# A change to a kernel

A Trainium2 kernel in raw Bass. Each change is traced through the code before it is run; then its result is given, and at the end why.

## The inputs

From the reference program:

~~~python
kernel_name = 'mk_decoder_preln_d1_seqx_r8_85ac7c'
~~~

The reference program's inputs, by name, type and shape:

~~~text
x: float32 [4, 256, 128]
ctx_1024: float32 [4, 1601, 128]
mask_Bx1xSxS2_ff0: float32 [4, 1, 256, 1601]
L0_attn_w_qkv: float32 [3072, 128]
L0_attn_w_proj: float32 [128, 1024]
L0_attn_b_proj: float32 [128]
L0_xattn_wo_w: float32 [128, 128]
L0_xattn_wo_b: float32 [128]
L0_ffn_Wgate: float32 [128, 8]
L0_ffn_bgate: float32 [8]
L0_ffn_W1: float32 [8, 128, 256]
L0_ffn_b1: float32 [8, 256]
L0_ffn_W2: float32 [8, 128, 256]
L0_ffn_b2: float32 [8, 256]
L0_ffn_Wg: float32 [8, 256, 256]
L0_ffn_bg: float32 [8, 256]
L0_ffn_Wl: float32 [8, 256, 256]
L0_ffn_bl: float32 [8, 256]
L0_ffn_W3: float32 [8, 256, 128]
L0_ffn_b3: float32 [8, 128]
~~~

## The kernel

This version passes the check below. Parts that the changes do not touch are left out, as marked.

~~~python
import concourse.bass as bass
from concourse import mybir
from contextlib import ExitStack
F32 = mybir.dt.float32
BF16 = mybir.dt.bfloat16
I16 = mybir.dt.int16
I32 = mybir.dt.int32
U32 = mybir.dt.uint32
ALU = mybir.AluOpType
ACT = mybir.ActivationFunctionType
AX = mybir.AxisListType
B, S, D = 4, 256, 128
T = B * S
NT = T // 128
S2 = 1601
KT = (S2 + 127) // 128
KFULL = S2 // 128
KTAIL = S2 - KFULL * 128
H, DH = 16, 64
HP = H // 2
XD = D // H
HG = H // 4
NE, FF = 8, 256
NG = 2 * HG
# ... lines 25 to 29 left out
OUT_TILES = ((0, S // 128), (S // 128, NT - S // 128), (NT - S // 128, NT))
LATER = (S // 128, NT)
FFN_TILES = ((0, NT - S // 128), (NT - S // 128, NT))
# ... lines 33 to 41 left out
DENSE_AT = tuple(range(5, 15))
GROUPS = B * HG
STEPS = KT * GROUPS
PAIRS = STEPS
# ... lines 46 to 48 left out
TAIL_AT = 4
UNITS = tuple(range(TAIL_AT)) + (KT - 1,) + tuple(range(TAIL_AT, KT - 1))
FINISH = (4, 7, 9)
def event_of(n):
    return 2 * (n // 3) + (n % 3 == 2)
EVENTS = event_of(2 * STEPS - 1) + 1
def halves(e):
    return (3 * (e // 2) + 2,) if e % 2 else (3 * (e // 2), 3 * (e // 2) + 1)
def pairs_at(e):
    return range(LEAD + 3 * e // 4, LEAD + 3 * (e + 1) // 4)
def maxima_with(p):
    s, i = divmod(p - KT, KT)
    return s if i == TAIL_AT and 0 <= s < GROUPS else None
def finish_at(e):
    for b in range(B - 1):
        late = e - event_of(2 * KT * HG * (b + 1) - 1)
        if late in FINISH:
            return b, FINISH.index(late)
    return None
def slot_table():
    order = []
    def pair_of_chunks(p):
        if p < PAIRS or maxima_with(p) is not None:
            order.append(("chunks", p))
    for p in range(LEAD):
        pair_of_chunks(p)
    for e in range(EVENTS):
        for p in pairs_at(e):
            pair_of_chunks(p)
        if finish_at(e):
            order.append(("finish",) + finish_at(e))
    order += [("finish", B - 1, piece) for piece in range(3)]
    table = {key: n for n, key in enumerate(order)}
    for s in range(GROUPS):
        table["maxima", s] = table["chunks", KT * (s + 1) + TAIL_AT]
    return table
SLOT = slot_table()
QUERIES_AT = (15, 17, 17)
PROJECT_AT = (2, 3, 4)
# ... lines 88 to 95 stand in the diff
    def step(self, ins):
        self.n += 1
        ins.then_inc(self.sem, 1)
        self.eng.wait_ge(self.sem, self.base + self.n)
    def later(self, ins):
        self.n += 1
        ins.then_inc(self.sem, 1)
    def join(self):
        self.eng.wait_ge(self.sem, self.base + self.n)
    def repetition(self, start, i, steps):
        self.base, self.n = start + i * steps, 0
    def after(self, start, repetitions, steps):
        assert self.n == steps, (self.n, steps)
        self.base, self.n = start + repetitions * steps, 0
def wait(eng, semaphore, value):
    if not isinstance(value, int) or value > 0:
        eng.wait_ge(semaphore, value)
def settle(eng, tally, i):
    if not isinstance(i, int):
        eng.sem_inc(tally, 1)
def batch_of(hp, b, steps):
    n = b + steps
    return (hp, n) if 0 <= n < B else (hp + 1, n - B) if n >= B else (hp - 1, n + B)
def repeat(eng, count, body):
    body(0)
    with eng.Fori(1, count - 1) as i:
        body(i)
    body(count - 1)
def decoder_layer(nc, x, ctx_in, mask, w_qkv, w_proj, b_proj, wo_w, wo_b, Wgate, bgate,
                  W1, b1, W2, b2, Wg, bg, Wl, bl, W3, b3, out):
    stack = ExitStack()
    with stack:
# ... lines 128 to 134 left out
        acc = x_in
# ... lines 136 to 141 left out
        xnT = sb("xnT", [128, T])
        stats = sb("stats", [128, NT, 6])
        meanvar = sb("meanvar", [128, NT, 2])
        var_eps = sb("var_eps", [128, NT])
        std = sb("std", [128, NT])
        rstd = sb("rstd", [128, NT])
# ... lines 148 to 154 left out
        wgate = sb("wgate", [128, NE])
# ... lines 156 to 172 left out
        gate = sb("gate", [128, NT, NE])
# ... lines 174 to 179 left out
        earlier = sb("earlier", [128, 128], BF16)
# ... lines 181 to 196 left out
        region_b = sb("region_b", [128, 2 * S2 + KT * D + KT * VCOLS + HP * S])
# ... lines 198 to 203 left out
        v_next = cut(region_b, KT * D).rearrange("p (t d) -> p t d", t=KT)
        v_aug = cut(region_b, KT * VCOLS).rearrange("p (t c) -> p t c", t=KT)
# ... lines 206 to 208 left out
        raw_0 = cut(q_words, KT * D).rearrange("p (t d) -> p t d", t=KT)
# ... lines 210 to 226 left out
        assert at <= 2 * S2 + KT * D + KT * VCOLS + HP * S
# ... lines 228 to 252 left out
        v_odd = cut(region_p, KT * (H * VW + 32 - VW)).rearrange("p (t c) -> p t c", t=KT)
        xoT = cut(region_p, HG * S).rearrange("p (g q) -> p g q", g=HG)
# ... lines 255 to 291 left out
        pair = [stack.enter_context(nc.psum_tensor(f"pair{i}", [128, 1024], F32)) for i in range(4)]
# ... lines 293 to 310 left out
        shift_loaded = sem("shift_loaded")
# ... lines 312 to 370 left out
        slot_done = sem("slot_done")
# ... lines 372 to 383 left out
        x2_made = sem("x2_made")
        gate_mm = sem("gate_mm")
# ... lines 386 to 398 left out
        copies_made = sem("copies_made")
# ... lines 400 to 419 left out
        w_rows = w_qkv.rearrange("(c h e) d -> e h c d", c=3, h=HP)
        mask_tiles = mask.rearrange("b a (t p) k -> (b a) t p k", p=128)
        CTX_ORDER = (0, 2, 3, 1)
        ctx_home = ((raw_0, raw_0[:, KFULL, :]), (raw_2, tail_2), (raw_3, tail_3), (v_next, v_next[:, KFULL, :]))
        def ctx_load(eng, b, home, signal):
            whole, tail = home
            eng.dma_start(whole[:, 0:KFULL, :],
                          ctx_in[b, 0:KFULL * 128, :].rearrange("(t p) d -> p t d", p=128)).then_inc(signal, 16)
            eng.dma_start(tail[0:KTAIL, :], ctx_in[b, KFULL * 128:S2, :]).then_inc(signal, 16)
        def half_of(h):
            return h // 2, h % 2 * 1024, (1024, S2 - 1024)[h % 2], pair[1 if h < 2 else 2]
        y_tiles = ydisp[0:2 * T, :].rearrange("(k t p) d -> k p t d", k=2, p=128)
        def half_load(eng, half):
            tiles = slice(half * NT // 2, (half + 1) * NT // 2)
            for u in range(RING_Y):
                eng.wait_ge(ydisp_written[u], 16 * len(range(u, NBLK, RING_Y)))
            for k in range(2):
                eng.dma_start(ytok[:, k, tiles, :], y_tiles[k, :, tiles, :]).then_inc(ytok_loaded[half], 16)
        def half_store(eng, half):
            tiles = slice(half * NT // 2, (half + 1) * NT // 2)
            eng.wait_ge(y_added[half], 1)
            eng.dma_start(out_tiles[:, tiles, :], acc[:, tiles, :]).then_inc(out_written, 16)
        def half_add(eng, half, signal):
            tiles = slice(half * NT // 2, (half + 1) * NT // 2)
            eng.wait_ge(ytok_loaded[half], 32)
            eng.wait_ge(acc_made, 1)
            eng.tensor_tensor(acc[:, tiles, :], acc[:, tiles, :], ytok[:, 0, tiles, :], ALU.add).then_inc(signal, 1)
            eng.wait_ge(signal, 1)
            eng.tensor_tensor(acc[:, tiles, :], acc[:, tiles, :], ytok[:, 1, tiles, :], ALU.add).then_inc(y_added[half], 1)
        up_bank = (pair[0][:, 0:512], pair[0][:, 512:1024])
# ... lines 450 to 455 stand in the diff
            return qnat_123.rearrange("p t h (a r) -> p (t h) a r", a=2)[:, :, :, 8 * p:8 * p + 8]
        @block.sync
        def _(sp):
            sp.dma_start(x_in[:, :, :], x_tiles).then_inc(x_loaded, 16)
            sp.dma_start(wnat[:, 0, :, :], w_rows[:, 0, :, :]).then_inc(wnat_loaded[0], 16)
            sp.dma_start(x1[:, :, :].rearrange("p t d -> p (t d)"), w_proj).then_inc(wproj_loaded, 16)
            ctx_load(sp, CTX_ORDER[0], ctx_home[0], ctx_loaded[0])
            for a in range(2):
                sp.dma_start(xo[:, :].rearrange("o (g a e) -> o a g e", g=HG, a=2)[:, a, :, :],
                             wo_w.rearrange("o (a g e) -> o a g e", a=2, g=HG)[:, a, :, :]).then_inc(small_loaded, 16)
            sp.dma_start(bproj_bc[:, :], b_proj.partition_broadcast(128)).then_inc(small_loaded, 16)
            sp.dma_start(wob_bc[:, :], wo_b.partition_broadcast(128)).then_inc(small_loaded, 16)
            sp.dma_start(bgate_bc[:, :], bgate.partition_broadcast(128)).then_inc(small_loaded, 16)
            sp.dma_start(wgate[:, :], Wgate).then_inc(small_loaded, 16)
            sp.dma_start(b3_sb[:, :], b3).then_inc(small_loaded, 16)
            sp.dma_start(wnat[:, 1, :, :], w_rows[:, 1, :, :]).then_inc(wnat_loaded[1], 16)
            for k in range(1, B):
                ctx_load(sp, CTX_ORDER[k], ctx_home[k], ctx_loaded[k])
                sp.dma_start(wnat[:, 2:HP, k - 1, :], w_rows[:, 2:HP, k - 1, :]).then_inc(wnat_loaded[2], 16)
            def image_store(k):
                sp.wait_ge(cast_made, 6 * (k + 1))
                for p, (i, j) in enumerate(PRODUCTS):
                    for a in range(2):
                        sp.dma_start(kimg[CTX_ORDER[k], 64 * a + 8 * p:64 * a + 8 * p + 8, :, :].rearrange("d h k -> h d k"),
                                     kparts[64 * a:64 * a + 64, k % 2, j, :]).then_inc(kimg_written[k % 2], 16)
            def ones_load(u):
                for a in range(2):
                    sp.dma_start(kstack[64 * a + SHIFT:64 * a + SROWS, u, :, :],
                                 ones.unsqueeze(1).broadcast_to([SROWS - SHIFT, HP, S2])).then_inc(ones_loaded, 16)
            for k in range(B):
# ... lines 486 to 492 left out
            def shift_load(s):
                b, g = divmod(s, HG)
                sp.wait_ge(slot_done, SLOT["maxima", s] + 1)
# ... lines 496 to 498 left out
            for s in range(GROUPS):
                shift_load(s)
            sp.wait_ge(mclamp_made, 2 * B)
            for j in range(NBLK):
                if j in (0, AHEAD):
                    part = j // AHEAD
                    sp.wait_ge(table_made, 1 + part)
                    sp.wait_ge(dispatched[part], 32 * (FFN_TILES[part][1] - FFN_TILES[part][0]))
# ... lines 507 to 515 left out
        def _(pool):
# ... lines 517 to 528 left out
            def move_values(nat, home, signal):
                for rows, tiles in ((128, slice(0, KFULL)), (KTAIL, slice(KFULL, KT))):
# ... lines 531 to 546 left out
            def pads_store(first, end):
                pool.dma_start(xdisp[first * 128:end * 128, 0:D + 1].rearrange("(n p) c -> p n c", p=128),
                               pad_row.unsqueeze(1).broadcast_to([128, end - first, D + 1])).then_inc(pads_written, 16)
# ... lines 550 to 590 left out
            def split_maxima(s):
                pool.wait_ge(nmax_made, s + 1)
                if s >= 2:
                    pool.wait_ge(slot_done, SLOT["maxima", s - 2] + 1)
# ... lines 595 to 618 left out
            for k in range(2):
                pool.iota(xrow[:, :, k, D + 1].bitcast(I32), pattern=[[128, NT]], base=k * T, channel_multiplier=1).then_inc(copies_made, 1)
            def experts_load():
                pool.wait_ge(shift_loaded, 32 * (GROUPS - 1))
                last = event_of(2 * KT * HG * (B - 1) - 1)
                pool.wait_ge(st_mm, last + 1)
                pool.wait_ge(xpv_mm, KT * HG * (B - 1))
# ... lines 626 to 632 left out
            for s in range(1, GROUPS):
                split_maxima(s)
                if s == GROUPS - 2:
                    experts_load()
                b, g = divmod(s, HG)
                if 1 <= b < B - 1 and g == 0:
                    pool.wait_ge(st_mm, event_of(2 * KT * HG * b - 1) + 1)
# ... lines 640 to 644 left out
                if b + 1 < B and g == 2:
                    if b:
                        pool.wait_ge(v_loaded, 32 * b)
                        pool.wait_ge(xpv_mm, KT * HG * b)
# ... lines 649 to 652 left out
            def dispatch(part):
                tiles = slice(*FFN_TILES[part])
                pool.wait_ge(xn_made, 4 + part)
                pool.tensor_copy(xrow[:, tiles, 1, 0:D], xrow[:, tiles, 0, 0:D]).then_inc(copies_made, 1)
                pool.wait_ge(copies_made, 3 + part)
                pool.wait_ge(slots_made, 1 + part)
                for t in range(*FFN_TILES[part]):
# ... lines 660 to 672 left out
        def _(pe):
# ... lines 674 to 679 left out
            def ctx_transposes(h):
# ... lines 681 to 684 left out
                elif h:
                    pe.wait_ge(qkv_rounded, 3 * (h - 1) + 3)
                for t in (range(0, 8), range(8, KT))[h % 2]:
# ... lines 688 to 693 left out
            def ctx_subtract(h, i):
                k, first, size, home = half_of(h)
# ... lines 696 to 698 left out
                for c in range(0, size, 512):
                    end = min(c + 512, size)
                    last = pe.matmul(home[:, c:end], negb, kparts[:, k % 2, i, first + c:first + end],
# ... lines 702 to 717 left out
            def project_qk(hp, c):
# ... lines 719 to 726 left out
                for n in range(2):
                    last = pe.matmul(qkv_home(hp, c)[:, n * 512:(n + 1) * 512], wT[:, c * 128:(c + 1) * 128],
                                     xnT[:, n * 512:(n + 1) * 512], start=True, stop=True)
                last.then_inc(qkv_mm, 1)
            def project_v(hp):
                pe.wait_ge(qkv_rounded, 3 * hp + 2 if hp else 1)
                for t in range(NT):
                    last = pe.matmul(qkv_home(hp, 2)[:, t * 128:(t + 1) * 128], xnT[:, t * 128:(t + 1) * 128],
                                     wT[:, 256:384], start=True, stop=True)
                last.then_inc(qkv_mm, 1)
            def dots(hp, b):
# ... lines 738 to 741 left out
                for h in range(2):
                    rows = slice(64 * h, 64 * h + 64)
# ... lines 744 to 789 left out
            def head_pair(hp):
                first, last = hp == 0, hp == HP - 1
                half = hp + 2 if hp + 2 < 2 * B else None
                for b in range(B):
# ... lines 794 to 800 left out
                    if half is not None and b == 2:
                        ctx_transposes(half)
                    if half is not None and b == 3:
                        ctx_subtract(half, 0)
                    if b < 2 and not last:
                        project_qk(hp + 1, b)
                    if (b or not first) and (b != 2 or last):
                        attn_values(*batch_of(hp, b, -1))
                    if half is not None and b == 3:
                        ctx_subtract(half, 1)
# ... lines 811 to 848 left out
            def chunks(p, masked):
                n, s, c, home = SLOT["chunks", p], p // KT, UNITS[p % KT], pair[SLOT["chunks", p] % 2]
                b, g = divmod(s, HG)
# ... lines 852 to 856 left out
                wait(pe, slot_done, n - 1)
# ... lines 858 to 866 left out
                if c < KT - 1:
# ... lines 868 to 879 left out
            def pair_of_chunks(p, masked):
                if p < PAIRS:
                    chunks(p, masked)
                elif maxima_with(p) is not None:
                    wait(pe, slot_done, SLOT["chunks", p] - 1)
                    maxima_T(maxima_with(p), pair[SLOT["chunks", p] % 2]).then_inc(slot_full, 1)
            def tile_scores(e, masked):
                wait(pe, expt_made, e - 1)
                for n in halves(e):
                    s, t = divmod(n // 2, KT)
# ... lines 890 to 893 left out
                for j in range(2):
                    for n in halves(e):
                        (s, t), a = divmod(n // 2, KT), n % 2
                        b, g = divmod(s, HG)
                        rows = 128 if t < KFULL else KTAIL
                        keys = slice(t * 128, t * 128 + rows)
# ... lines 900 to 909 left out
            def tile_values(m):
                s, t = divmod(m, KT)
                b, g = divmod(s, HG)
# ... lines 913 to 917 left out
                pe.wait_ge(expt_made, event_of(2 * m + 1) + 1)
                for j in range(2):
                    for a in range(2):
                        n, h = 2 * m + a, 2 * a + j
                        c, k = VW * (HP * a + 2 * g + j), n % 3 * CHUNK + j * S
                        last = pe.matmul(pair[3][32 * h:32 * h + 32, 512 + s % 2 * S:512 + (s % 2 + 1) * S],
                                         v_heads[b % 2][0:rows, t, c:c + 32], pT[0:rows, n // 3 % 2, k:k + S],
                                         start=(t == 0), stop=(t == KT - 1))
                last.then_inc(xpv_mm, 1)
            def finish_tiles(b, piece, home):
                n = SLOT["finish", b, piece]
                wait(pe, slot_done, n - 1)
                if piece == 0:
                    pe.wait_ge(xoT_made, HG * (b + 1))
                    for t in range(2):
                        for g in range(HG):
# ... lines 934 to 936 left out
                elif piece == 1:
                    pe.wait_ge(slot_done, SLOT["finish", b, 0] + 1)
                    for t in range(2):
                        last = pe.transpose(home[:, t * 128:(t + 1) * 128], cnat[:, t, :], ident[:, :])
                    last.then_inc(slot_full, 1)
                else:
                    pe.wait_ge(slot_done, SLOT["finish", b, 1] + 1)
                    for t in range(2):
                        last = pe.matmul(home[:, t * 128:(t + 1) * 128], cT[:, t * 128:(t + 1) * 128], woT[:, :],
                                         start=True, stop=True)
                    last.then_inc(slot_full, 1)
            def cross_attention(masked):
                for p in range(LEAD):
                    if p in PROJECT_AT:
                        t = 5 + PROJECT_AT.index(p)
                        project_out(1 if t < OUT_TILES[1][1] else 2, (t, t + 1))
                    pair_of_chunks(p, masked)
                    if p in DENSE_AT:
                        dense(pair[3][:, 512:1024])
                    for b in range(1, B):
                        if QUERIES_AT[b - 1] == p:
                            queries_T(b, pair[2 + (b + 1) % 2])
                pe.wait_ge(qstack_made, B)
                tile_scores(0, masked)
                for e in range(EVENTS + 1):
                    if e + 1 < EVENTS:
                        tile_scores(e + 1, masked)
                    for m in range(STEPS):
                        if event_of(2 * m + 1) == e - 1:
                            tile_values(m)
                    if e < EVENTS:
                        for p in pairs_at(e):
                            pair_of_chunks(p, masked)
                        if finish_at(e):
# ... lines 971 to 977 stand in the diff
                    if e == RANK_AT:
                        ranks(0)
                        totals(0)
# ... lines 981 to 987 stand in the diff
                first, end = FFN_TILES[part]
                pe.wait_ge(consts_made, 1)
                pe.wait_ge(member_made, 1 + part)
                bank = rank_bank.rearrange("p (t e) -> p t e", t=NT)
                pe.matmul(bank[:, first:end, :], earlier[:, :], member[:, first:end, :], start=True, stop=True)
                for i in range(end - 1):
                    then = max(first, i + 1)
                    last = pe.matmul(bank[:, then:end, :], all_ones[:, :],
                                     member[:, i, :].unsqueeze(1).broadcast_to([128, end - then, NE]),
                                     start=False, stop=True, skip_group_check=True)
                last.then_inc(rank_mm, 1)
            def totals(part):
                bank, end = total_bank[part], FFN_TILES[part][1]
                for t in range(end):
                    last = pe.matmul(bank, all_ones[:, :], member[:, t, :], start=(t == 0), stop=(t == end - 1))
                last.then_inc(total_mm, 1)
            def biases_T():
                pe.wait_ge(experts_loaded, 16 * 9)
                for f in range(2):
                    last = pe.transpose(bias_bank[:, f * 4 * NE:(f + 1) * 4 * NE], bias_nat[0:4 * NE, f * 128:(f + 1) * 128],
                                        ident[0:4 * NE, 0:4 * NE])
                last.then_inc(bias_rows_T, 1)
            def last_finish():
                finish_tiles(B - 1, 0, pair[2])
                finish_tiles(B - 1, 1, pair[3][:, 0:256])
                biases_T()
                finish_tiles(B - 1, 2, pair[3][:, 256:512])
            pe.wait_ge(flag_made, 1)
            flag = pe.value_load(mask_flag[0:1, :].bitcast(U32))
            with pe.If(flag == 0):
# ... lines 1018 to 1022 left out
            xn_transposes(5, pair[2], FFN_TILES[1])
# ... lines 1024 to 1092 left out
        def _(act):
            def ctx_cast(h, i):
                k, first, size, home = half_of(h)
# ... lines 1096 to 1101 left out
                act.activation(kparts[:, k % 2, i, first:first + size], home[:, 0:size], ACT.Copy).then_inc(cast_made, 1)
            def std_of(n, tiles=(0, NT)):
                act.wait_ge(var_made, n)
                act.activation(std[:, slice(*tiles)], var_eps[:, slice(*tiles)], ACT.Sqrt).then_inc(std_made, 1)
# ... lines 1106 to 1139 left out
            xn_move(1, xnT[:, :], pair[2][:, :])
# ... lines 1141 to 1153 left out
            def head_pair(hp):
                first, last = hp == 0, hp == HP - 1
                half = hp + 2 if hp + 2 < 2 * B else None
                for b in range(B):
# ... lines 1158 to 1160 left out
                    if b or not first:
                        attn_move(*batch_of(hp, b, -1))
                    if half is not None and b == 3:
                        ctx_cast(half, 1)
# ... lines 1165 to 1170 left out
                    if half is not None and b >= 2:
                        ctx_cast(half, 0 if b == 2 else 2)
# ... lines 1173 to 1194 left out
            for t in range(*LATER):
                last = act.activation(xn[:, t, :].rearrange("p (h a d) -> p a h d", a=2, d=XD),
                                      x1[:, t, :].rearrange("p (a h d) -> p a h d", a=2, d=XD),
                                      ACT.Identity, scale=rstd[:, t:t + 1], bias=nbias[:, t:t + 1])
# ... lines 1199 to 1214 left out
            def tile_exp(e):
                first, last = halves(e)[0], halves(e)[-1]
                rows = 128 if first // 2 % KT < KFULL or last // 2 % KT < KFULL else KTAIL
                k, size = first % 3 * CHUNK, CHUNK * (last + 1 - first)
# ... lines 1219 to 1221 left out
                act.activation(pT[0:rows, first // 3 % 2, k:k + size], home[0:rows, 0:size], ACT.Exp).then_inc(expt_made, 1)
            def group_move(s):
                act.wait_ge(xpv_mm, KT * (s + 1))
                if s >= HG:
                    act.wait_ge(slot_full, SLOT["finish", s // HG - 1, 0] + 1)
                act.activation(xoT[:, s % HG, :], pair[3][:, 512 + s % 2 * S:512 + (s % 2 + 1) * S], ACT.Copy).then_inc(xoT_made, 1)
            def weights_exp(part):
                tiles = slice(*FFN_TILES[part])
                act.wait_ge(gdiff_made, 1 + part)
                act.activation(gw[:, tiles, 1], gw[:, tiles, 0], ACT.Exp).then_inc(gexp_made, 1)
            for e in range(EVENTS):
                tile_exp(e)
                for s in range(GROUPS - 1):
                    if e == event_of(2 * KT * (s + 1) - 1) + 1:
                        group_move(s)
                if e == WEIGHTS_AT:
                    weights_exp(0)
                if e == XNT_AT + 2:
                    xn_move(2, xnT[:, 0:128 * FFN_TILES[0][1]], pair[0][:, 0:128 * FFN_TILES[0][1]])
            group_move(GROUPS - 1)
# ... lines 1242 to 1244 left out
            std_of(4, FFN_TILES[1])
            xn_move(3, xnT[:, 128 * FFN_TILES[1][0]:T], pair[2][:, 0:T - 128 * FFN_TILES[1][0]])
# ... lines 1247 to 1261 left out
                               scale=xblk[:, j % RING_X, D:D + 1]).then_inc(yblk_made, 1)
            def stage_up(j):
                if j in (0, AHEAD):
                    act.wait_ge(table_made, 1 + j // AHEAD)
                expert[j] = act.value_load(table[0:1, 1, j:j + 1], min_val=0, max_val=NE - 1)
                wait(act, up_mm, j - 1)
                act.activation(staged[:, j % 2, 0:2 * FF], w12[:, bass.ds(expert[j] * (2 * FF), 2 * FF)],
                               ACT.Copy).then_inc(wup_staged, 1)
            def stage_gl(j):
                wait(act, gl_mm, j - 1)
                act.activation(staged[:, j % 2, 2 * FF:6 * FF], wgl[:, bass.ds(expert[j] * (4 * FF), 4 * FF)],
                               ACT.Copy).then_inc(wgl_staged, 1)
            act.wait_ge(experts_loaded, 16 * 9)
            expert = [None] * NBLK
            stage_up(0)
            block_move(0)
            stage_gl(0)
            for j in range(NBLK + 2):
                if j + 1 < NBLK:
                    block_move(j + 1)
                    stage_up(j + 1)
                if j >= 2:
                    y_move(j - 2)
                if 1 <= j <= NBLK:
                    gate_silu(j - 1)
                if j + 1 < NBLK:
                    stage_gl(j + 1)
            act.wait_ge(comb_T, 1)
            act.activation(combT[:, :, :].rearrange("e t p -> e (t p)"), pair[0][0:NE, :], ACT.Copy).then_inc(combT_made, 1)
            half_load(act, 1)
            half_store(act, 1)
# ... lines 1293 to 1299 stand in the diff
                chain.step(dve.tensor_scalar(root.bitcast(I32), var_eps[:, cut_].bitcast(I32), 1, None, ALU.logical_shift_right))
# ... lines 1301 to 1310 stand in the diff
                chain.step(last)
            def norm_var(tiles):
                for t in range(*tiles):
                    last = dve.bn_aggr(meanvar[:, t, :], stats[:, t, :])
                chain.step(last)
                cut_ = slice(*tiles)
                return dve.tensor_scalar(var_eps[:, cut_], meanvar[:, cut_, 1], LN_EPS, None, ALU.add)
            def norm_apply(n, src, tiles):
                for t in range(*tiles):
                    out_, in_ = xn[:, t, :] if n < 4 else xrow[:, t, 0, 0:D], src[:, t, :]
                    if n == 2:
                        out_, in_ = out_.rearrange("p (h a d) -> p a h d", a=2, d=XD), in_.rearrange("p (a h d) -> p a h d", a=2, d=XD)
                    last = dve.tensor_scalar(out_, in_, meanvar[:, t, 0:1], rstd[:, t:t + 1], ALU.subtract, ALU.mult)
                last.then_inc(xn_made, 1)
            def norm_inverse(root, tiles):
                dve.wait_ge(std_made, root)
                return dve.reciprocal(rstd[:, slice(*tiles)], std[:, slice(*tiles)])
            def layer_norm(n, root, src, tiles=(0, NT), meanwhile=None):
                norm_stats(src, tiles)
                norm_var(tiles).then_inc(var_made, 1)
                if meanwhile:
                    meanwhile()
                chain.step(norm_inverse(root, tiles))
                norm_apply(n, src, tiles)
            def truncate(out_, floor16):
                return dve.scalar_tensor_tensor(out_, floor16, 0.0, floor16, ALU.is_lt, ALU.add)
            dve.wait_ge(x_loaded, 16)
            layer_norm(1, 1, x_in)
            dve.wait_ge(small_loaded, 16 * 7)
            chain.step(dve.tensor_scalar(bproj_fx[:, :], bproj_bc[:, :], FXP * NUDGE, -0.5, ALU.mult, ALU.add))
            def make_qkv(hp, c):
# ... lines 1342 to 1372 left out
            def mask_probe(u, slot, half):
                dve.wait_ge(probe_loaded[slot], 16 * (u + 1) if slot else 16)
                keys = slice(0, S2 // 2) if half == 0 else slice(S2 // 2, S2)
                home = mask_hi[:, bass.ds(2 * u + half, 1)] if slot and not isinstance(u, int) else mask_hi[:, 2 * u + half:2 * u + half + 1]
# ... lines 1377 to 1381 left out
            def head_pair(hp):
                chain.repetition(start, hp, steps)
                first, last = (isinstance(hp, int) and hp == end for end in (0, HP - 1))
                for b in range(B):
# ... lines 1386 to 1394 left out
                    if b or not first:
# ... lines 1396 to 1401 left out
                    if b == 0 and not first:
                        make_qkv(hp, 2)
                    if b >= 2 and not first and not last:
# ... lines 1405 to 1407 left out
                    if b == 2 and last:
                        for half in range(2):
                            mask_probe(HP - 2, 1, half)
            repeat(dve, HP, head_pair)
            chain.after(start, HP, steps)
            def out_floor(c):
                first, end = OUT_TILES[c]
                floor16 = qkv16[:, 0, 128 * first:128 * end].rearrange("p (t d) -> p t d", t=end - first)
                dve.wait_ge(proj_mm, c + 1)
                dve.scalar_tensor_tensor(floor16, out_home[c].rearrange("p (t d) -> p t d", t=end - first), NUDGE,
                                         bproj_fx[:, :].unsqueeze(1).broadcast_to([128, end - first, D]),
                                         ALU.mult, ALU.add).then_inc(out_moved, 1)
            def out_add(tiles, number):
                first, end = tiles
                cut_ = slice(first, end)
                floor16 = qkv16[:, 0, 128 * first:128 * end].rearrange("p (t d) -> p t d", t=end - first)
                chain.step(truncate(xn[:, cut_, :], floor16))
                dve.scalar_tensor_tensor(x1[:, cut_, :], xn[:, cut_, :], 1.0 / FXP, x_in[:, cut_, :], ALU.mult,
                                         ALU.add).then_inc(x1_made, 1)
                dve.wait_ge(x1_made, number)
            def out_first():
                tiles = slice(*OUT_TILES[0])
# ... lines 1430 to 1447 left out
            def out_later(p):
                if p == OUT_AT:
# ... lines 1450 to 1453 left out
                    norm_stats(x1, LATER)
                if p == VAR_AT:
                    norm_var(LATER).then_inc(var_made, 1)
                if p == ROOT_AT:
                    chain.step(norm_inverse(3, LATER))
                    dve.scalar_tensor_tensor(nbias[:, slice(*LATER)], meanvar[:, slice(*LATER), 0], -1.0, rstd[:, slice(*LATER)],
                                             ALU.mult, ALU.mult).then_inc(rstd_made, 1)
            out_first()
            def chunk_maxima(p):
                n, s, c = SLOT["chunks", p], p // KT, UNITS[p % KT]
# ... lines 1464 to 1468 left out
                if c < KT - 1:
# ... lines 1470 to 1475 left out
                last.then_inc(slot_done, 1)
                if p % KT == KT - 1:
                    dve.wait_ge(slot_done, n + 1)
                    wait(dve, nparts_made, s - 1)
                    dve.tensor_reduce(nmax[:, s % 2, :], smax[:, s % 2, :, :], AX.X, ALU.max, negate=True).then_inc(nmax_made, 1)
            def maxima_move(s, home):
                wait(dve, shift_loaded, 32 * (s - 1))
                return dve.tensor_copy(nmT[:, s % 2, :], maxima_in(home))
            def pair_of_chunks(p):
                if p < PAIRS:
                    chunk_maxima(p)
                elif maxima_with(p) is not None:
                    dve.wait_ge(slot_full, SLOT["chunks", p] + 1)
                    maxima_move(maxima_with(p), pair[SLOT["chunks", p] % 2]).then_inc(slot_done, 1)
            def finish_tiles(b, piece, home):
                n = SLOT["finish", b, piece]
                if piece == 0:
                    dve.wait_ge(slot_full, n + 1)
                    heads = home[:, :].rearrange("p (t h c) -> p t h c", t=2, h=H)
                    chain.step(dve.reciprocal(rsum_x[:, :, :], heads[:, :, :, XD]))
                    dve.tensor_tensor(cnat.rearrange("p t (h c) -> p t h c", h=H), heads[:, :, :, 0:XD],
                                      rsum_x[:, :, :].unsqueeze(3).broadcast_to([128, 2, H, XD]), ALU.mult).then_inc(slot_done, 1)
                elif piece == 1:
                    dve.wait_ge(slot_full, n + 1)
                    dve.tensor_copy(cT, home[:, 0:S]).then_inc(slot_done, 1)
                else:
                    dve.wait_ge(slot_full, n + 1)
                    wait(dve, x2_made, b)
                    dve.tensor_tensor(xo2, home[:, 0:S].rearrange("p (t d) -> p t d", t=2),
                                      wob_bc[:, :].unsqueeze(1).broadcast_to([128, 2, D]), ALU.add).then_inc(slot_done, 1)
                    dve.wait_ge(slot_done, n + 1)
                    dve.scalar_tensor_tensor(acc[:, 2 * b:2 * b + 2, :], xo2, 0.0, x1[:, 2 * b:2 * b + 2, :], ALU.max,
                                             ALU.add).then_inc(x2_made, 1)
            def route(part):
                first, end = FFN_TILES[part]
# ... lines 1511 to 1517 stand in the diff
                chain.step(last)
                dve.tensor_tensor(gw[:, tiles, 0], gtop[:, tiles, 1], gtop[:, tiles, 0], ALU.subtract).then_inc(gdiff_made, 1)
                for t in range(first, end):
                    last = dve.max_index(gidx[:, t, :], gtop[:, t, :], gate[:, t, :])
                chain.step(last)
                chain.step(dve.tensor_copy(gidf[:, tiles, :], gidx[:, tiles, :]))
                dve.wait_ge(iota_made, 1)
                for k in range(2):
                    last = dve.tensor_tensor(pick[:, k, tiles, :], iota_e[:, :].unsqueeze(1).broadcast_to(every),
                                             gidf[:, tiles, k:k + 1].broadcast_to(every), ALU.is_equal)
                chain.step(last)
                dve.tensor_tensor(member[:, tiles, :], pick[:, 0, tiles, :], pick[:, 1, tiles, :], ALU.add).then_inc(member_made, 1)
                dve.wait_ge(gexp_made, 1 + part)
                chain.step(dve.tensor_scalar(gw[:, tiles, 2], gw[:, tiles, 1], 1.0, None, ALU.add))
                chain.step(dve.reciprocal(xrow[:, tiles, 0, D], gw[:, tiles, 2]))
                chain.step(dve.tensor_tensor(xrow[:, tiles, 1, D], gw[:, tiles, 1], xrow[:, tiles, 0, D], ALU.mult))
                dve.wait_ge(consts_made, 7)
                dve.wait_ge(rank_mm, 1 + part)
                chain.step(dve.tensor_tensor(place[:, tiles, :], rank_bank.rearrange("p (t e) -> p t e", t=NT)[:, tiles, :],
                                             home_e[:, :].unsqueeze(1).broadcast_to(every), ALU.add))
                for k in range(2):
                    last = dve.tensor_tensor(slot_at[:, k, tiles, :], pick[:, k, tiles, :], place[:, tiles, :], ALU.mult)
                chain.step(last)
                for k in range(2):
                    last = dve.tensor_reduce(slotf[:, k, tiles], slot_at[:, k, tiles, :], AX.X, ALU.add)
                chain.step(last)
                dve.tensor_copy(slots[:, :, tiles], slotf[:, :, tiles]).then_inc(slots_made, 1)
                for k in range(2):
                    last = dve.tensor_tensor(pickw[:, k, tiles, :], pick[:, k, tiles, :],
                                             xrow[:, tiles, k, D:D + 1].broadcast_to(every), ALU.mult)
# ... lines 1548 to 1550 left out
            def block_table(first, end, leap):
                count = end - first
                every = [128, count, NE]
                rows, experts = tablef[:, 0, first:end], tablef[:, 1, first:end]
                past_ = past[:, 0:count, :]
                chain.step(dve.tensor_tensor(past_, iota_j[:, 0:count].unsqueeze(2).broadcast_to(every),
# ... lines 1557 to 1561 left out
                chain.step(dve.tensor_tensor(rows, rows, iota_row[:, 0:count], ALU.add))
                if first:
                    chain.step(dve.tensor_scalar(rows, rows, ahead[:, 0:1], None, ALU.add))
                dve.tensor_copy(table[:, :, first:end], tablef[:, :, first:end]).then_inc(table_made, 1)
            def blocks_in(part):
                square = [128, NE, NE]
                dve.wait_ge(total_mm, 1 + part)
                chain.step(dve.tensor_tensor(over, total_bank[part].unsqueeze(2).broadcast_to(square),
                                             (whole_128, steps_128)[part][:, :].unsqueeze(1).broadcast_to(square),
                                             (ALU.is_ge, ALU.is_gt)[part]))
                chain.step(dve.tensor_reduce(nblocks, over, AX.X, ALU.add))
                chain.step(dve.tensor_tensor(over, nblocks.unsqueeze(1).broadcast_to(square), upto[:, :, :], ALU.mult))
                dve.tensor_scalar(leaps, nblocks, -128.0, float(T), ALU.mult, ALU.add)
                chain.step(dve.tensor_reduce(ends, over, AX.X, ALU.add))
            def blocks_ahead():
                blocks_in(0)
                block_table(0, AHEAD, leaps)
                dve.wait_ge(table_made, 1)
                chain.step(dve.tensor_tensor(nblocks, ends, nblocks, ALU.subtract))
                dve.tensor_scalar(nblocks, nblocks, float(AHEAD), 128.0, ALU.min, ALU.mult)
                chain.step(dve.tensor_scalar(ends, ends, float(AHEAD), None, ALU.min))
                dve.tensor_copy(taken[:, :], ends)
                chain.step(dve.scalar_tensor_tensor(ahead[:, :], ends, 128.0, nblocks, ALU.mult, ALU.subtract))
                chain.step(dve.memset(leap_ahead[:, :], 0.0))
                chain.step(dve.tensor_copy(leap_ahead[:, 0:NE - 1], ahead[:, 1:NE]))
            def blocks_behind():
                blocks_in(1)
                dve.tensor_tensor(leaps, leaps, leap_ahead[:, :], ALU.add)
                chain.step(dve.tensor_tensor(ends, ends, taken[:, :], ALU.subtract))
                block_table(AHEAD, NBLK, leaps)
            for p in range(LEAD):
                out_later(p)
                pair_of_chunks(p)
            for e in range(EVENTS):
                for p in pairs_at(e):
                    pair_of_chunks(p)
# ... lines 1598 to 1610 stand in the diff
            finish_tiles(B - 1, 1, pair[3][:, 0:256])
            finish_tiles(B - 1, 2, pair[3][:, 256:512])
            dve.wait_ge(x2_made, B)
            layer_norm(5, 4, acc, FFN_TILES[1])
            route(1)
            dve.wait_ge(biasT_made, 1)
            expert = [None] * NBLK
            def zed_of(j):
                if j in (0, AHEAD):
                    dve.wait_ge(table_made, 1 + j // AHEAD)
                expert[j] = dve.value_load(table[0:1, 1, j:j + 1], min_val=0, max_val=NE - 1)
                dve.wait_ge(up_mm, j + 1)
                wait(dve, gl_mm, j - 1)
                chain.step(dve.tensor_tensor(upb.rearrange("p (m t) -> p m t", m=4), up_bank[j % 2].rearrange("p (m t) -> p m t", m=4),
                                             bias_T[:, bass.ds(expert[j] * 8, 4)].unsqueeze(2).broadcast_to([128, 4, 128]), ALU.add))
                dve.tensor_tensor(zed[:, j % 2, :], upb[:, 0:FF], upb[:, FF:2 * FF], ALU.mult).then_inc(z_made, 1)
            def gl_bias(j):
                dve.wait_ge(gl_mm, j + 1)
                dve.tensor_tensor(glb[:, j % 2, :].rearrange("p (m t) -> p m t", m=4), gl_bank[j % 2].rearrange("p (m t) -> p m t", m=4),
                                  bias_T[:, bass.ds(expert[j] * 8 + 4, 4)].unsqueeze(2).broadcast_to([128, 4, 128]),
                                  ALU.add).then_inc(glb_made, 1)
            def ogl_of(j):
                dve.wait_ge(silu_made, j + 1)
                wait(dve, y_mm, j - 1)
                dve.tensor_tensor(ogl[:, j % 2, :], silu[:, j % 2, :], glb[:, j % 2, FF:2 * FF], ALU.mult).then_inc(ogl_made, 1)
            for j in range(NBLK + 1):
                if j < NBLK:
                    zed_of(j)
                if j >= 1:
                    gl_bias(j - 1)
# ... lines 1641 to 1644 left out
            dve.tensor_tensor(acc[:, :, :], acc[:, :, :], pair[1][:, :].rearrange("p (t d) -> p t d", t=NT),
# ... lines 1646 to 1665 left out
~~~

## The check

Each version is built for the chip and then run in the instruction-level simulator with its race detector on. The run must end, and the outputs must be finite and agree with the reference within bounds. A version can fail by a data race, a semaphore race, a deadlock, NaN or inf, wrong values, a read of memory that it has not written, or a refusal by the build. The simulator fills memory that was never written with NaN and refuses most reads of bytes that still belong to an earlier tile.

## Change 1, to the kernel above

~~~diff
--- before.py
+++ after.py
@@ -88,8 +88,9 @@
 OUT_AT, VAR_AT, ROOT_AT = 4, 6, 7
 MAXIMA_AT = 4 * REST // 2 * 2 + 60
 assert MAXIMA_AT + 64 <= CHUNK
-X2_AT = event_of(2 * (KT * (GROUPS - 2) + KT - 2)) - 2
-XNT_AT, GATE_AT, WEIGHTS_AT, RANK_AT = X2_AT + 5, X2_AT + 9, X2_AT + 12, X2_AT + 14
+NORM_AT = tuple(event_of(2 * KT * HG * (B - 1) - 1) + late for late in (14, 17, 20, 23, 26))
+ROUTE_AT = next(e for e in range(EVENTS) if PAIRS + TAIL_AT in pairs_at(e))
+XNT_AT, GATE_AT, WEIGHTS_AT, RANK_AT = ROUTE_AT - 4, ROUTE_AT, ROUTE_AT + 3, ROUTE_AT + 4
 class Chain:
     def __init__(self, eng, sem):
         self.eng, self.sem, self.base, self.n = eng, sem, 0, 0
@@ -450,6 +451,7 @@
         gl_bank = (pair[1][:, 0:512], pair[1][:, 512:1024])
         xT_bank, y_bank = pair[2][:, 512:640], pair[3][:, 512:640]
         bias_bank = pair[0][:, 800:800 + 8 * NE]
+        gate_bank = pair[1][:, 640:640 + NT * NE]
         rank_bank, total_bank = pair[1][:, 512:512 + NT * NE], (pair[0][:, 768:768 + NE], pair[3][:, 512:512 + NE])
         xn_later = xn[:, slice(*LATER), :].rearrange("p t (h a d) -> p (t h) a d", a=2, d=XD)
         def later_rows(p):
@@ -971,7 +973,7 @@
                             b, piece = finish_at(e)
                             finish_tiles(b, piece, pair[SLOT["finish", b, piece] % 2])
                     if e == XNT_AT:
-                        pe.wait_ge(slot_done, SLOT["maxima", GROUPS - 1] + 1)
+                        pe.wait_ge(slot_done, SLOT["chunks", PAIRS - 1] + 1)
                         xn_transposes(4, pair[0], FFN_TILES[0])
                     if e == GATE_AT:
                         gates(0)
@@ -981,7 +983,7 @@
             def gates(part):
                 pe.wait_ge(xnT_made, 2 + part)
                 for t in range(*FFN_TILES[part]):
-                    last = pe.matmul(pair[1][:, t * NE:(t + 1) * NE], xnT[:, t * 128:(t + 1) * 128], wgate[:, :],
+                    last = pe.matmul(gate_bank[:, t * NE:(t + 1) * NE], xnT[:, t * 128:(t + 1) * 128], wgate[:, :],
                                      start=True, stop=True)
                 last.then_inc(gate_mm, 1)
             def ranks(part):
@@ -1293,7 +1295,7 @@
         @block.vector
         def _(dve):
             chain = Chain(dve, dve_step)
-            def norm_root(tiles):
+            def norm_guess(tiles):
                 cut_ = slice(*tiles)
                 root, half, square = rstd[:, cut_], std[:, cut_], meanvar[:, cut_, 1]
                 chain.step(dve.tensor_scalar(half, var_eps[:, cut_], -0.5, None, ALU.mult))
@@ -1301,10 +1303,26 @@
                 chain.step(dve.tensor_copy(square, root.bitcast(I32)))
                 chain.step(dve.tensor_scalar(square, square, -1.0, ROOT_MAGIC, ALU.mult, ALU.add))
                 chain.step(dve.tensor_copy(root.bitcast(I32), square))
+            def norm_newton(tiles):
+                cut_ = slice(*tiles)
+                root, half, square = rstd[:, cut_], std[:, cut_], meanvar[:, cut_, 1]
                 for _ in range(3):
                     chain.step(dve.tensor_tensor(square, root, root, ALU.mult))
                     chain.step(dve.tensor_tensor(square, square, half, ALU.mult))
                     chain.step(dve.scalar_tensor_tensor(root, square, 1.5, root, ALU.add, ALU.mult))
+            def norm_early(piece):
+                if piece == 0:
+                    dve.wait_ge(x2_made, B - 1)
+                    norm_stats(acc, FFN_TILES[0])
+                elif piece == 1:
+                    chain.step(norm_var(FFN_TILES[0]))
+                elif piece == 2:
+                    norm_guess(FFN_TILES[0])
+                elif piece == 3:
+                    norm_newton(FFN_TILES[0])
+                else:
+                    dve.wait_ge(copies_made, 2)
+                    norm_apply(4, acc, FFN_TILES[0])
             def norm_stats(src, tiles):
                 for t in range(*tiles):
                     last = dve.bn_stats(stats[:, t, :], src[:, t, :])
@@ -1511,7 +1529,7 @@
                 tiles, count = slice(first, end), end - first
                 every = [128, count, NE]
                 dve.wait_ge(gate_mm, 1 + part)
-                chain.step(dve.tensor_tensor(gate[:, tiles, :], pair[1][:, first * NE:end * NE].rearrange("p (t e) -> p t e", t=count),
+                chain.step(dve.tensor_tensor(gate[:, tiles, :], gate_bank[:, first * NE:end * NE].rearrange("p (t e) -> p t e", t=count),
                                              bgate_bc[:, :].unsqueeze(1).broadcast_to(every), ALU.add))
                 for t in range(first, end):
                     last = dve.max(gtop[:, t, :], gate[:, t, :])
@@ -1598,13 +1616,9 @@
                 if finish_at(e):
                     b, piece = finish_at(e)
                     finish_tiles(b, piece, pair[SLOT["finish", b, piece] % 2])
-                if e == X2_AT:
-                    dve.wait_ge(x2_made, B - 1)
-                    dve.wait_ge(copies_made, 2)
-                    norm_stats(acc, FFN_TILES[0])
-                    chain.step(norm_var(FFN_TILES[0]))
-                    norm_root(FFN_TILES[0])
-                    norm_apply(4, acc, FFN_TILES[0])
+                if e in NORM_AT:
+                    norm_early(NORM_AT.index(e))
+                if e == ROUTE_AT:
                     route(0)
                     blocks_ahead()
             finish_tiles(B - 1, 0, pair[2])
~~~

### Trace

**Step 1. The diff, hunk by hunk.**
- Constants: `X2_AT` goes; `NORM_AT` (five events) and `ROUTE_AT` come; `XNT_AT`, `GATE_AT`, `WEIGHTS_AT`, `RANK_AT` become `ROUTE_AT` -4, 0, +3, +4.
- New view `gate_bank = pair[1][:, 640:704]`, in the second bank of pair 1.
- PE at `XNT_AT`: the `slot_done` wait names chunk 207 instead of the last maxima.
- `gates` writes `gate_bank` instead of `pair[1][:, 0:64]`.
- `norm_root` splits into `norm_guess` and `norm_newton`; `norm_early(piece)` is added, over `stats`, `meanvar`, `var_eps`, `std`, `rstd`, `xrow`.
- `route` reads `gate_bank`.
- The vector loop runs the norm in five events, then `route(0)` and `blocks_ahead()` at `ROUTE_AT`.

**Step 2. Numbers.** KT = 13, GROUPS = 16, PAIRS = 208. `event_of(415)` = 276, so EVENTS = 277. `event_of(2*13*12-1)` = `event_of(311)` = 207, so `NORM_AT` = 221, 224, 227, 230, 233. The finishes of b = 2 fall at 211, 214, 216.

The definition of LEAD is left out. The earlier version bounds it: the vector engine entered `route(0)` at event 255 and needed `gate_mm` from PE, which first waited for the last maxima's `slot_done`. Pair 212 was therefore at or before event 255, which gives LEAD ≥ 21. With LEAD = 21, index 191 needs 3(e+1) ≥ 764, so `ROUTE_AT` = 254; a larger LEAD makes it earlier.

That 254 uses index 191 as the last one covered: floor(3(e+1)/4) must exceed 191, so 3(e+1) ≥ 768 and `ROUTE_AT` = 255. This replaces 254. Then XNT = 251, WEIGHTS = 258, RANK = 259.

**Step 3. Slots.** For such LEAD the nine finishes of b = 0..2 precede chunk 207. Chunk 207 has slot 207 + 9 = 216, on `pair[0]`. Pair 212 is the only pair past 207 with an entry (`maxima_with(212)` = 15): slot 217, on `pair[1]`. Chunk 206 has slot 215, on `pair[1]`.

**Step 4. Does PE overwrite a live `pair[0]` at XNT?** The new wait is `slot_done` ≥ 217, so slots 0 to 216 have been read. Slot 217 is on the other pair. Chunk 207 lies five pairs before 212, six or seven events earlier, so it is issued at least two events before XNT. The old wait for 218 would have hung here, since 212 is now issued four events after XNT. The transposes fill columns 0:768 and the wait covers them.

**Step 5. `gate_bank` against earlier contents.** Chunk 206's reads of `pair[1]` are covered by the same wait for 217. Score tiles and values use pairs 2 and 3 where printed: `pair[3][..., 512 + ...]` carries the values, and the scores' home is in a left-out line.

**Step 6. Do the gate matmuls meet the maxima?** At `ROUTE_AT` PE issues `maxima_T(15, pair[1])`, then `gates(0)`, with no wait for the vector engine's `maxima_move`. The Trainium skill, on the PSUM page, states that two engines on one bank and quadrant at once collide even at disjoint columns. The bank of the maxima decides.

`assert MAXIMA_AT + 64 <= CHUNK`, with `k = n % 3 * CHUNK + j * S` and two halves in a 1024-column pair, makes CHUNK 512. A block starting at `MAXIMA_AT` therefore ends inside the first bank, while gates now sit in the second. In the old place, 0:64, they would have met. `maxima_in` is left out, so a copy of the block in the second half cannot be ruled out from print; the visible constant names one 64-column block below 512.

**Step 7. Gates and ranks share a bank.** `ranks(0)` waits `member_made`, which follows the chained read of `gate_bank`. Its `start=True` clears bits for the bank but leaves data, and gate columns do not accumulate. Columns 512:576 and 640:704 are disjoint. For part 1, `gates(1)` waits `xnT_made` 3, after `xn_move(3)`, which follows norm 5 and thus `route(0)`'s last read of the rank bank. `gl_bank[1]` also lies there, and `ranks(1)` follows `gates(1)` by data.

**Step 8. Deadlock at ROUTE.** The vector engine does `maxima_move(15)`, then `route(0)`.
- `gate_mm`: PE at ROUTE waits `xnT_made` 2, from ACT at ROUTE-2, which needs PE's transposes at ROUTE-4, which need `xn_made` from event 233.
- ACT at ROUTE+3 waits `gdiff_made`, produced once gates are read.
- PE at ROUTE+4 waits `member_made`, produced before the `gexp_made` wait.
- PE's tiles up to ROUTE+5 need exponentials up to ROUTE+3, which precede `weights_exp` in ACT's order.
- Group 15's scores start at event 260 and need the shift rows; `slot_done` 218 is raised before `route(0)` begins.

No cycle appears.

**Step 9. The split norm.** Piece 0 waits `x2_made` ≥ 3, raised at event 216. `norm_var` is wrapped in `chain.step`; `norm_guess` leaves `half` in `std` and `root` in `rstd`; `norm_newton` rebuilds the same views. Between 221 and 233 only chunk maxima run on this queue, and the printed ones touch none of these buffers. `meanvar[..., 0]` survives. ACT's reads of `rstd` for LATER come before its `tile_exp` loop, hence before `x2_made` 3 through `expt_made`, `xpv_mm` and `slot_full`.

**Step 10. Is `xrow` free at event 233?** The iotas write column D+1 of every tile and both k, and must persist; `copies_made` ≥ 2 still guards `norm_apply`. A live tenant would already have been hit. Pool's copy in `dispatch(0)` writes columns 0:D of k = 1, disjoint from column D written by `route`.

**Step 11. Names.** `ROUTE_AT` uses `pairs_at` and `TAIL_AT`, defined above it. Printed lines call `norm_root` and `X2_AT` nowhere else; the left-out lines cannot be checked.

**Step 12. Weighing.** No printed line shows a failure. The riskiest new access is `gates(0)` writing `pair[1]` beside the vector engine's read of the last maxima; the move to column 640, with `MAXIMA_AT + 64 <= CHUNK`, separates the banks. A pass is expected, with a bank conflict the likeliest alternative.

Verdict before the run: it passes the check (chance of passing: 77 in 100).

### Result

The version passed the check. It also gave the right result on a Trainium2 chip.

## Why change 1 passed

A near version failed with a data race:

~~~text
PsumBankConflict: PSUM bank conflict (core 0): DVE READ(pair1) and the earlier PE WRITE(pair1) both use PSUM bank 2, partitions 0-31, and nothing orders them: the earlier instruction is PE instruction #2976 and engine DVE is only synchronized with PE instructions through #2970.
Prior Instruction I-5024 :  PE Matmult out=[dt.float32@pair1_set+40:[[1024, 128], [1, 8]]] in=[dt.float32@wgate_set:[[8, 128], [1, 8]], dt.float32@xnT_set+640:[[1024, 128], [1, 128]]] start_tensor_calc=True stop_tensor_calc=True tile_size=(128, 128) tile_position=(0, 0)  update:S[gate_mm]++1
[cut]
~~~

From that version to this one:

~~~diff
--- before.py
+++ after.py
@@ -452,4 +452,5 @@
         xT_bank, y_bank = pair[2][:, 512:640], pair[3][:, 512:640]
         bias_bank = pair[0][:, 800:800 + 8 * NE]
+        gate_bank = pair[1][:, 640:640 + NT * NE]
         rank_bank, total_bank = pair[1][:, 512:512 + NT * NE], (pair[0][:, 768:768 + NE], pair[3][:, 512:512 + NE])
         xn_later = xn[:, slice(*LATER), :].rearrange("p t (h a d) -> p (t h) a d", a=2, d=XD)
@@ -983,5 +984,5 @@
                 pe.wait_ge(xnT_made, 2 + part)
                 for t in range(*FFN_TILES[part]):
-                    last = pe.matmul(pair[1][:, t * NE:(t + 1) * NE], xnT[:, t * 128:(t + 1) * 128], wgate[:, :],
+                    last = pe.matmul(gate_bank[:, t * NE:(t + 1) * NE], xnT[:, t * 128:(t + 1) * 128], wgate[:, :],
                                      start=True, stop=True)
                 last.then_inc(gate_mm, 1)
@@ -1529,5 +1530,5 @@
                 every = [128, count, NE]
                 dve.wait_ge(gate_mm, 1 + part)
-                chain.step(dve.tensor_tensor(gate[:, tiles, :], pair[1][:, first * NE:end * NE].rearrange("p (t e) -> p t e", t=count),
+                chain.step(dve.tensor_tensor(gate[:, tiles, :], gate_bank[:, first * NE:end * NE].rearrange("p (t e) -> p t e", t=count),
                                              bgate_bc[:, :].unsqueeze(1).broadcast_to(every), ALU.add))
                 for t in range(first, end):
~~~

The rule comes from the Trainium skill's PSUM page and the message: two engines on one bank and quadrant must be ordered, even at disjoint columns.

At `ROUTE_AT` the PE issues `maxima_T(15, pair[1])` (slot 217), then `gates(0)`. The vector engine's `maxima_move` of that slot is not awaited. In the kernel before the change, `pe.wait_ge(slot_done, SLOT["maxima", GROUPS - 1] + 1)`, that is 218, put the gates after it. The new wait names chunk 207 and stops at 217. What keeps the version right is `gate_bank = pair[1][:, 640:640 + NT * NE]`, in the pair's second bank.

The near version differs only in writing the gates at `pair[1][:, t * NE:(t + 1) * NE]` and reading them at `pair[1][:, first * NE:end * NE]`. Its message shows `pair1_set+40` with `xnT_set+640`: t = 5, the last of six gate matmuls. DVE is synchronized through #2970, six before #2976, which fits gates that directly follow the maxima transposes. The reading instruction is cut from the message; it is likely `maxima_move(15)`. Bank 2 is the first bank of `pair1`, so the maxima lie there.

The trace in hindsight. Step 6 decided it: it found no wait between `maxima_T` and `gates(0)`, and said that in columns 0:64 "they would have met", as the near version's run shows. Its doubt that a copy of the maxima could lie in the second half, left open by `maxima_in`, is settled by the pass. One value is false: step 2's "`ROUTE_AT` = 254"; 3(e+1) must reach 768, giving 255 at LEAD = 21, and the same step corrects this. Slots 216 and 217, the waits 217 and 218 and events 207, 216, 221 to 233 and 260 recount correctly. Steps 2, 3 and 8 rest on LEAD, which is left out: only its lower bound is derived, and an event after 233 for `XNT_AT` is assumed. Step 5 leaves the scores' home unseen. The pass shows no fault in either.

To carry over. When a wait is weakened so that PE work may start before another engine has read its PSUM block, compare banks and quadrants, not columns, of every later PE write with that block.
